# A change to a kernel

A Trainium2 kernel in raw Bass. Each change is traced through the code before it is run; then its result is given, and at the end why.

## The inputs

From the reference program:

~~~python
kernel_name = 'mk_flamingo_gated_d2_seqx_r4_f0cb65'
~~~

The reference program's inputs, by name, type and shape:

~~~text
x: float32 [16, 100, 256]
ctx_1024: float32 [16, 361, 256]
mask_Bx1xSxS2_bk1: bool [16, 1, 100, 361]
g_xattn: float32 [2]
g_ffn: float32 [2]
L0_xattn_Wq: float32 [256, 256]
L0_xattn_bq: float32 [256]
L0_xattn_Wk: float32 [256, 256]
L0_xattn_bk: float32 [256]
L0_xattn_Wv: float32 [256, 256]
L0_xattn_bv: float32 [256]
L0_xattn_Wo: float32 [256, 256]
L0_xattn_bo: float32 [256]
L0_ffn_W_gate_router: float32 [256, 8]
L0_ffn_expert_bias: float32 [8]
L0_ffn_Wg: float32 [8, 256, 192]
L0_ffn_Wu: float32 [8, 256, 192]
L0_ffn_Wd: float32 [8, 192, 256]
L0_ffn_Wg_s: float32 [256, 192]
L0_ffn_Wu_s: float32 [256, 192]
L0_ffn_Wd_s: float32 [192, 256]
L1_xattn_W_q: float32 [256, 256]
L1_xattn_W_k: float32 [256, 256]
L1_xattn_W_v: float32 [256, 256]
L1_xattn_W_o: float32 [256, 256]
L1_xattn_b_o: float32 [256]
L1_ffn_gate_W: float32 [8, 256]
L1_ffn_gate_b: float32 [8]
L1_ffn_wi_W: float32 [1024, 256]
L1_ffn_wi_b: float32 [1024]
L1_ffn_wo_W: float32 [256, 1024]
L1_ffn_wo_b: float32 [256]
L1_ffn_lora_A: float32 [8, 4, 256]
L1_ffn_lora_B: float32 [8, 1024, 4]
~~~

## The kernel

This version passes the check below. Parts that the changes do not touch are left out, as marked.

~~~python
import concourse.bass as bass
from concourse import mybir
from contextlib import ExitStack
F32 = mybir.dt.float32
F32R = mybir.dt.float32r
BF16 = mybir.dt.bfloat16
U8 = mybir.dt.uint8
U32 = mybir.dt.uint32
ALU = mybir.AluOpType
ACT = mybir.ActivationFunctionType
AX = mybir.AxisListType
B, S, S2, D, H = 16, 100, 361, 256, 16
HD = D // H
P = 128
KT = D // P
HH = H // KT
GB = 4
NG = B // GB
# ... lines 19 to 45 left out
NPIECE = 3
# ... lines 47 to 52 left out
def build(nc, io, out):
    ctx = ExitStack()
    with ctx:
# ... lines 56 to 59 left out
        def dram(name, shape, dt):
            return nc.dram_tensor(name, shape, dt, kind="Internal").ap()
        ps = ctx.enter_context(nc.psum_tensor("ps", [P, 8, 512], F32))
        x_sb = sb("x_sb", [S, B, D])
        ident = sb("ident", [P, P])
        iota8 = sb("iota8", [S, E])
        w_attn = [{n: sb(f"w{n}{l}", [P, KT, D]) for n in "qko"} for l in range(2)]
        bq4 = [sb(f"bq4_{l}", [P, KT]) for l in range(2)]
        bk = [sb(f"bk_{l}", [P, KT]) for l in range(2)]
        bvT = sb("bvT", [P, KT])
        gbo = [sb(f"gbo{l}", [S, D]) for l in range(2)]
        bo_b = [sb(f"bo_b{l}", [S, D]) for l in range(2)]
        gates = sb("gates", [P, 4])
# ... lines 73 to 77 left out
        xn = sb("xn", [S, GB, D])
        xT = sb("xT", [P, KT, B * S])
# ... lines 80 to 87 left out
        s_const = sem("const_loaded")
        s_x = [sem(f"x_or_router_weights_loaded{g}") for g in range(NG)]
        s_wbc = s_x
        s_wa = [{n: sem(f"attn{l}_w{n}") for n in "kqvo"} for l in range(2)]
# ... lines 92 to 94 left out
        s_gates = sem("gates_ready")
        s_bo = sem("output_biases_folded")
        s_xg = sem("gated_output_bias_added")
        s_wg = sem("router_and_gate_weights_loaded")
        Q0, F0, Q1, F1N = range(4)
        GE = NG - 1
        NBANKS = ((6, 6, 6, 6), (2, 2, 2, 6), (6, 6, 6, 6), (2, 2, 2, 6))
        LBANK = (4, 5, 4, 6)
        PARTS = ((0, GE), (GE, NG))
        LORA_RUNS = ((0, 1), (1, GE), (GE, NG))
        NORM_AT = (6, 8, 10)
        sn = {n: sem(f"norm_{n}") for n in ("stat", "mv", "veps", "rstd", "xn", "xnT", "xT")}
        sq = [{n: sem(f"q_{n}{u}") for n in ("ready", "q1", "rest1", "q2", "q3", "stored")} for u in range(2)]
        JQ = NG // 2
        AN = ("k_ready", "k1", "k_rest1", "k2", "k3", "v_ready", "v_copied", "bias", "biasT", "s_ready", "max",
              "mhi", "msplit", "mT", "mp", "sT", "exp", "pv", "o_copied", "oT", "rec", "on", "onT", "onT_copied", "wo", "x")
# ... lines 111 to 126 left out
        T = {}
        def overlay(place, *groups):
            base, end = nc.sbuf_base, nc.sbuf_base
            for group in groups:
                with ExitStack() as scope:
                    for name, shape, dt in group:
                        T[name] = scope.enter_context(nc.sbuf_tensor(name, shape, dt))
# ... lines 134 to 144 left out
        overlay("weight_place",
                [("Wg", [P, KT, FTOT], F32), ("Wu", [P, KT, FTOT], F32), ("Wd", [P, NFT0, D], F32)],
                [("Wgl", [P, KT, FTOT], F32R), ("Wul", [P, KT, FTOT], F32R), ("Wdl", [P, NFT0, D], F32R)],
                [("wiT", [P, KT, F1], F32), ("woT", [P, NFT1, D], F32), ("BT", [LROWS, F1], F32)],
                [("wil", [P, KT, F1], F32R), ("wol", [P, NFT1, D], F32R)])
# ... lines 150 to 152 left out
        overlay("stack_place",
# ... lines 154 to 157 left out
                + [("oT_sb", [P, HQ * S], F32), ("onv", [S, D], F32), ("onT", [P, KT, S], F32)],
                [(f"hhi{p}", [P, GT], F32R) for p in range(2)]
                + [("Wgh", [P, KT, FTOT], F32R), ("Wuh", [P, KT, FTOT], F32R), ("Wdh", [P, NFT0, D], F32R)],
                [(f"hhi{p}_place", [P, GT], F32) for p in range(2)]
                + [("wih", [P, KT, F1], F32R), ("BTs", [LROWS, F1], F32R), ("woh", [P, NFT1, D], F32R),
# ... lines 163 to 172 left out
        rTs, oT_sb, onv, onT = (T[n] for n in ("rTs", "oT_sb", "onv", "onT"))
        overlay("context_place",
                [(f"cT{p}", [P, KT, NKT * P], F32) for p in range(2)] + [(f"wv{l}", [P, KT, D], F32) for l in range(2)],
                [(f"cTl{p}", [P, KT, NKT * P], F32R) for p in range(2)] + [(f"wvl{l}", [P, KT, D], F32R) for l in range(2)])
        cT, cTl = ([T[f"{n}{p}"] for p in range(2)] for n in ("cT", "cTl"))
        cTh = [asb(f"cTh{p}", [P, KT, NKT * P], F32R) for p in range(2)]
        wvh = asb("wvh", [P, KT, D], F32R)
        wvl = [T[f"wvl{l}"] for l in range(2)]
        for l in range(2):
            w_attn[l]["v"] = T[f"wv{l}"]
# ... lines 183 to 197 left out
        wsel = asb("wsel", [S, B, E])
        wsum = asb("wsum", [S, B])
        wrec = asb("wrec", [S, B])
        wtok = asb("wtok", [S, B, E])
        sg = [asb(f"sg{p}", [P, GT]) for p in range(2)]
        WgA = asb("WgA", [P, KT, GA])
        gb_b = asb("gb_b", [S, E1])
        wib = asb("wib", [P, NFT1])
        wob = asb("wob", [P, KT])
        rm = T["rm"]
        EARLY = ([(Wgh[:, k, :], Wg[:, k, :], Wgl[:, k, :]) for k in range(KT)],
                 [(wih[:, :, :], wiT[:, :, :], wil[:, :, :]), (BTs[:, :], BT[:, :], BTs[2 * LR:, :])])
        def bc(ap, shape):
            return ap.to_broadcast(shape)
        def tile_rows0(i):
            return F - P if i == 1 else P
        def scaled(i):
# ... lines 215 to 221 stand in the diff
        START = 1
        def v_parts(l, n):
            return START + l * (B + 1) + n + 2
        def ctx_width(l, n):
            return NKT * P if l == 0 and isinstance(n, int) and n < 2 else S2
        COUNTED = [sc_hi, sc_lo] + [v for d in (sn, *sq, sa[0], s0, sa[1], s1) for v in d.values()]
        block = ctx.enter_context(nc.Block())
        @block.sync
        def _(sp):
            def ctx_load(l, n, p, fresh):
                a, d = sa[l], sd
                if not fresh:
                    sp.wait_ge(a["v_ready"], START + 2 * (n - 1))
                    sp.sem_inc(s_held, 1)
                sp.dma_start(cT[p][:, :, 0:S2], io["ctxT"][n]).then_inc(d["ctx"][p], 16)
            def mask_load(n, p, fresh):
                if not fresh:
                    sp.wait_ge(sa[0]["biasT"], START + n - 1)
                    sp.sem_inc(s_held, 1)
                sp.dma_start(masku[p][:, :], io["mask"][n]).then_inc(s_mask[p], 16)
                sp.dma_start(maskTu[p][:, :, :], io["maskT"][n]).then_inc(s_mask[p], 16)
# ... lines 243 to 269 left out
                hs = slice(half * HH, (half + 1) * HH)
                sp.dma_start(QS[p][0:SROWS, hs, :],
                             scr_q[:, :, :, bass.ds(n * S, S)].rearrange("j k (d h) n -> (j k d) h n", h=H)[:, hs]).then_inc(sd["kload"][half][p], 16)
            def q_store(l, g, parts=range(NPIECE)):
                u = g % 2
                q = sq[u]
                for r in range(NST):
                    if QPART[r] not in parts:
                        continue
                    if QPART[r] == 0:
                        sp.wait_ge(q["q1"], START + KT * (l * JQ + g // 2 + 1))
                    elif QPART[r] == 1:
                        sp.wait_ge(q["q2"], START + l * JQ + g // 2 + 1)
                    else:
                        sp.wait_ge(q["q3"], START + l * JQ + g // 2 + 1)
                    sp.dma_start(scr_q[r, :, :, g * GT:(g + 1) * GT].rearrange("k p n -> p k n"),
                                 qp[u][:, QPART[r], :, :]).then_inc(q["stored"], 16)
            def x_load(g):
# ... lines 288 to 298 stand in the diff
                sp.dma_start(wob[:, :], io["L1_ffn_wo_b"]).then_inc(s_const, 16)
            def expert_up(e, w):
                dst, src, loaded = ((Wg, "L0_ffn_Wg", s_wg), (Wu, "L0_ffn_Wu", s_wf[0]))[w]
                sp.dma_start(dst[:, :, bass.ds(F + e * F, F)], io[src][e].rearrange("(k p) f -> p k f", p=P)).then_inc(loaded, 16)
            def expert_down(j):
                rows = io["L0_ffn_Wd"].rearrange("e f d -> (e f) d")[bass.ds(j * P, P)]
                sp.dma_start(Wd[:, bass.ds(2 + j, 1), :], rows.rearrange("(t p) d -> p t d", p=P)).then_inc(s_wf[0], 16)
            def shared_weights():
                sp.dma_start(Wr[:, :, :], io["L0_ffn_W_gate_router"].rearrange("(k p) e -> p k e", p=P)).then_inc(s_wg, 16)
                sp.dma_start(Wg[:, :, 0:F], io["L0_ffn_Wg_s"].rearrange("(k p) f -> p k f", p=P)).then_inc(s_wg, 16)
                sp.dma_start(Wu[:, :, 0:F], io["L0_ffn_Wu_s"].rearrange("(k p) f -> p k f", p=P)).then_inc(s_wf[0], 16)
                sp.dma_start(Wd[:, 0, :], io["L0_ffn_Wd_s"][0:P]).then_inc(s_wf[0], 16)
                sp.dma_start(Wd[0:F - P, 1, :], io["L0_ffn_Wd_s"][P:F]).then_inc(s_wf[0], 16)
            def later_weights():
                for n in "kqvo":
                    sp.dma_start(w_attn[1][n][:, :, :], io[f"L1_xattn_W_{n}"].rearrange("(k p) n -> p k n", p=P)).then_inc(s_wa[1][n], 16)
                sp.dma_start(WgA[:, :, 0:E1 * R1], io["loraAT"].rearrange("(k p) n -> p k n", p=P)).then_inc(s_wf[1], 16)
                sp.dma_start(WgA[:, :, E1 * R1:GA], io["gateT"].rearrange("(k p) n -> p k n", p=P)).then_inc(s_wf[1], 16)
                sp.dma_start(wib[:, :], io["L1_ffn_wi_b"]).then_inc(s_wf[1], 16)
# ... lines 318 to 339 left out
            def attn(l):
                if l == 1:
                    sp.wait_ge(sa[0]["x"], START + B)
                ctx_load(l, 0, 0, True)
                if l == 0:
                    x_load(0)
                    x_load(1)
                ctx_load(l, 1, 1, True)
                if l == 0:
                    mask_load(0, 0, True)
                    x_load(2)
                    x_load(3)
                    mask_load(1, 1, True)
                    sp.wait_ge(s_started, 3)
                else:
                    sp.wait_ge(s0["y"], START + NFT0 * NG)
                    sp.wait_ge(s_ones, 32)
                    for p in range(2):
                        sp.dma_start(KS[p][SROWS:KSROWS, :], scr_ones).then_inc(s_rows, 16)
# ... lines 359 to 367 stand in the diff
                ctx_load(l, 2, 0, False)
                k_store(l, 1, 1, l * IB)
                q_store(l, 1)
                for half in range(2):
                    k_load(l, 1, 1, l * IB, half, True)
                    q_load(l, 1, 1, half)
                if l == 0:
                    small_vectors()
                    sp.wait_ge(s_vones, NKEPT)
                    sp.dma_start(KS[0][SROWS:KSROWS, :], KS[1][SROWS:KSROWS, :]).then_inc(s_rows, 16)
                    sp.dma_start(KS[0][0:SROWS, H * S2:], KS[1][0:SROWS, H * S2:]).then_inc(s_rows, 16)
                    sp.dma_start(scr_ones, KS[1][SROWS:KSROWS, :]).then_inc(s_ones, 16)
                    sp.dma_start(scr_pad, KS[1][0:SROWS, H * S2:]).then_inc(s_ones, 16)
                k_store(l, 2, 0, 1 + l * IB)
                max_load(l, 0, 0)
                q_store(l, 2)
                if l == 0:
                    mask_load(2, 0, False)
                q_store(l, 3)
# ... lines 387 to 407 left out
            def load_router(g):
                for j in range(E // 2):
                    e = slice(2 * j, 2 * j + 2)
                    sp.dma_start(wbc[:, e, :], scr_w[e, bass.ds(g * GT, GT)].partition_broadcast(P)).then_inc(s_wbc[j], 16)
# ... lines 412 to 426 left out
        def _(pool):
# ... lines 428 to 432 left out
            def norm(p, g):
                t = slice(g * GB, (g + 1) * GB)
                pool.wait_ge(sn["mv"], START + B * p + GB * (g + 1))
                nc.gpsimd.tensor_scalar(var_eps[:, t], mean_var[:, t, 1], EPS, None, ALU.add).then_inc(sn["veps"], 1)
                pool.wait_ge(sn["veps"], START + NG * p + g + 1)
                nc.gpsimd.tensor_tensor(rstd[:, t], var_eps[:, t], neg_half[:, t], ALU.pow).then_inc(sn["rstd"], 1)
# ... lines 439 to 456 left out
            def add_bias(l, g):
                pool.wait_ge(s_bo, 5)
                pool.wait_ge(sn["xn"], START + B * 2 * l + GB * (g + 1))
                t = slice(g * GB, (g + 1) * GB)
                nc.gpsimd.tensor_tensor(x_sb[:, t, :], x_sb[:, t, :], bc(gbo[l][:, :].unsqueeze(1), [S, GB, D]),
                                        ALU.add).then_inc(s_xg, 1)
            def attn(l):
# ... lines 464 to 468 left out
                if l == 0:
                    norm(Q0, 0)
                    for p in range(2):
                        nc.gpsimd.memset(V1[p][:, :, :, :], 1.0).then_inc(s_vones, 1)
                    norm(Q0, 1)
                    k3(l, 0)
                    split_q(0)
                    norm(Q0, 2)
# ... lines 477 to 479 left out
                    norm(Q0, 3)
                    pool.wait_ge(sn["rstd"], START + NG * (Q0 + 1))
# ... lines 482 to 490 left out
                else:
# ... lines 492 to 497 left out
                    norm(Q1, GE)
# ... lines 499 to 517 left out
                for g in range(GE):
# ... lines 519 to 521 left out
            norm(F0, GE)
            def scale_hidden(g, last):
                for i in range(2, NFT0):
# ... lines 525 to 540 left out
                                                ALU.mult).then_inc(s0["h"], 1)
                    if last and i + 3 in NORM_AT:
                        pool.wait_ge(s0["h"], START + scaled(NFT0 - 1) * g + scaled(i))
                        norm(Q1, NORM_AT.index(i + 3))
                        pool.wait_ge(sn["rstd"], START + NG * Q1 + NORM_AT.index(i + 3) + 1)
            with pool.Fori(0, NG - 1) as g:
                scale_hidden(g, False)
            scale_hidden(NG - 1, True)
            attn(1)
            pool.wait_ge(sa[1]["x"], START + B)
            norm(F1N, GE)
        @block.scalar
        def _(act):
            w0 = [w_attn[0][n] for n in "kqvo"]
            act.dma_start(w0[0][:, :, :], io["L0_xattn_Wk"].rearrange("(k p) n -> p k n", p=P)).then_inc(s_wa[0]["k"], 16)
            act.dma_start(bk[0][:, :], io["L0_xattn_bk"]).then_inc(s_bias, 16)
            act.dma_start(bq4[0][:, :], io["L0_xattn_bq"]).then_inc(s_bias, 16)
            act.dma_start(ident[:, :], io["ident"]).then_inc(s_ident, 16)
# ... lines 559 to 564 stand in the diff
            def norm(p, g):
                act.wait_ge(sn["xnT"], START + GB + B * p + GB * (g + 1))
                bank = NBANKS[p][g]
                nc.scalar.activation(xT[:, :, g * GT:(g + 1) * GT], ps[:, bank:bank + KT, 0:GT], ACT.Copy).then_inc(sn["xT"], 1)
            def scale_q(l):
                act.wait_ge(s_wa[l]["q"], 16)
                nc.scalar.activation(w_attn[l]["q"][:, :, :], w_attn[l]["q"][:, :, :], ACT.Copy, scale=SCALE).then_inc(s_wq[l], 1)
            def q_first(l, g):
                u, j = g % 2, g // 2
                q = sq[u]
                act.wait_ge(q["stored"], START + 16 * NST * (l * JQ + j))
                for m in range(KT):
                    act.wait_ge(q["ready"], START + KT * (l * JQ + j) + m + 1)
                    nc.scalar.activation(qp[u][:, 0, m, :], ps[:, QBANK[g] + m, 0:GT], ACT.Identity,
                                         bias=bq4[l][:, m:m + 1]).then_inc(q["q1"], 1)
            def q_second(l, g):
                u, j = g % 2, g // 2
# ... lines 582 to 592 left out
            def split_first(l):
                act.wait_ge(s_wa[l]["v"], 16)
                nc.scalar.activation(wvh[:, :, :], w_attn[l]["v"][:, :, :], ACT.Copy).then_inc(sc_hi, 1)
# ... lines 596 to 606 left out
            def v_copy(l, n, p, part):
# ... lines 608 to 612 left out
                else:
                    nc.scalar.activation(V1[p][0:KROWS[2], 2, :, 0:HD],
                                         ps[0:KROWS[2], 5, 0:D].rearrange("p (h e) -> p h e", h=H), ACT.Copy).then_inc(a["v_copied"], 1)
# ... lines 616 to 619 left out
            def copy_on(l, b):
                a = sa[l]
                act.wait_ge(a["onT"], START + b + 1)
                nc.scalar.activation(onT[:, :, :], ps[:, 7, 0:KT * S], ACT.Copy).then_inc(a["onT_copied"], 1)
# ... lines 624 to 666 left out
            def attn(l):
# ... lines 668 to 672 left out
                if l == 0:
                    norm(Q0, 0)
                k_first(l, 0, 1, None)
                k_second(l, 0)
                q_first(l, 0)
                q_second(l, 0)
                if l == 0:
                    act.wait_ge(s_setup, NSETUP)
                    split_first(0)
                    norm(Q0, 1)
                for m in range(KT):
                    k_first(l, 1, m, (0, l * IB + 1))
                q_first(l, 1)
                k_second(l, 1)
                q_second(l, 1)
                if l == 0:
                    act.wait_ge(s_vones, 2)
                for part in range(2):
                    v_copy(l, 0, 0, part)
# ... lines 692 to 697 stand in the diff
                    k_first(l, 2, m, (1, l * IB + 1))
# ... lines 699 to 707 stand in the diff
                q_second(l, 2)
                q_first(l, 3)
                q_second(l, 3)
                step(l, 0, 0, l * IB, False, True, True, True)
                step(l, 1, 1, l * IB, True, True, True, True)
                with act.Fori(1, B // 2 - 2) as i:
                    for u in range(2):
                        step(l, 2 * i + u, u, i + l * IB, True, True, True, True)
                for b in range(B - 4, B):
                    if b == B - 1:
                        if l == 0:
                            act.wait_ge(s_wg, 16 * NWG)
                        else:
                            act.wait_ge(s_wf[1], 16 * (5 + LPROD))
                        high(ffn[l], *EARLY[l][0][:2])
                    step(l, b, b % 2, b // 2 + l * IB, True, b + 3 < B, b + 2 < B, b + 1 < B)
                norm(2 * l + 1, 2)
# ... lines 725 to 733 left out
                if l == 0:
                    high(s0, Wuh[:, 1, :], Wu[:, 1, :])
                    tokens_high(s0, 0, "u", NFT0)
            def high(s, dst, src):
                nc.scalar.activation(dst, src, ACT.Copy).then_inc(s["whi"], 1)
            def tokens_high(s, g, ups, count):
                act.wait_ge(s[ups], START + count * g)
                nc.scalar.activation(xh[:, :, :], xT[:, :, bass.ds(g * GT, GT)], ACT.Copy).then_inc(s["xh"], 1)
            ffn = (s0, s1)
            attn(0)
            def scores(part):
                b0, b1 = (g * GB for g in PARTS[part])
                act.wait_ge(s0["lg"], START + part + 1)
                nc.scalar.activation(sc[:, b0:b1, :], ps[0:S, 6 + part, 0:(b1 - b0) * E], ACT.Sigmoid).then_inc(s0["sc"], 1)
            def copy_router(part):
                g0, g1 = PARTS[part]
                act.wait_ge(s0["wT"], START + part + 1)
# ... lines 751 to 756 stand in the diff
            def hidden_high(i, g):
                rows = tile_rows0(i)
                act.wait_ge(s0["y"], START + NFT0 * g + max(i - 1, 0))
                if i < 2:
                    act.wait_ge(s0["gu"], START + NFT0 * g + i + 1)
                else:
                    act.wait_ge(s0["h"], START + scaled(NFT0 - 1) * g + scaled(i))
                nc.scalar.activation(hhi[i % 2][0:rows, :], hh[i % 2][0:rows, :], ACT.Copy).then_inc(s0["hi"], 1)
            def group0(g, first, last):
                for i in range(NFT0):
                    rows = tile_rows0(i)
                    act.wait_ge(s0["g"], START + NFT0 * g + i + 1)
                    act.wait_ge(s0["gu"], START + NFT0 * g + max(i - 1, 0))
                    nc.scalar.activation(sg[i % 2][0:rows, :], ps[0:rows, i % 2, 0:GT], ACT.Silu).then_inc(s0["silu"], 1)
                    if first and i == 1:
                        copy_router(0)
                    if i > 0:
                        hidden_high(i - 1, g)
                    if first and i == 5:
                        norm(F0, GE)
                    if first and i == 7:
                        copy_logits(0, GE)
# ... lines 779 to 797 left out
            act.dma_start(wiT[:, :, :], io["wiT"].rearrange("(k p) n -> p k n", p=P)).then_inc(s_wf[1], 16)
            act.dma_start(woT[:, :, :], io["woT"].rearrange("(t p) n -> p t n", p=P)).then_inc(s_wf[1], 16)
            for r in range(LPROD):
                act.dma_start(BT[r * LR:(r + 1) * LR, :], io["loraBT"]).then_inc(s_wf[1], 16)
            attn(1)
            high(s1, woh[:, :, :], woT[:, :, :])
            def copy_lora(run):
                g0, g1 = LORA_RUNS[run]
                act.wait_ge(s1["rT"], START + (2 if g0 == GE else 1))
# ... lines 807 to 810 left out
            def group1(g, first, last):
                for i in range(NFT1):
# ... lines 813 to 817 left out
                    if first and i == 4:
                        norm(F1N, GE)
                    if first and i == 5:
                        copy_logits(1, GE)
# ... lines 822 to 834 left out
        def _(dve):
# ... lines 836 to 840 left out
            def stats(p, b, done, count):
                dve.wait_ge(done, START + count)
                dve.sem_inc(s_held, 1)
                nc.vector.bn_stats(stat[:, b, :], x_sb[:, b, :]).then_inc(sn["stat"], 1)
            def stats_end(p, b0, b1):
                dve.wait_ge(sn["stat"], START + B * p + b1)
                for b in range(b0, b1):
                    nc.vector.bn_aggr(mean_var[:, b, :], stat[:, b, :]).then_inc(sn["mv"], 1)
            def norm(p, g):
                dve.wait_ge(sn["rstd"], START + NG * p + g + 1)
                if p > 0:
                    dve.wait_ge((sa[0], s0, sa[1])[p - 1]["x"], START + GB * (g + 1))
                for t in range(GB):
                    b = g * GB + t
                    dve.wait_ge(sn["xnT"], START + B * p + b + 1)
                    nc.vector.tensor_scalar(xn[:, t, :], x_sb[:, b, :], mean_var[:, b, 0:1], rstd[:, b:b + 1],
                                            ALU.subtract, ALU.mult).then_inc(sn["xn"], 1)
# ... lines 858 to 865 left out
            def pick(r, n, base, b0, b1):
# ... lines 867 to 878 left out
                for j in range(n):
                    nc.vector.tensor_tensor(oh[:, j, bs, :], bc(iota8[:, :].unsqueeze(1), sh), bc(ixf[:, bs, j:j + 1], sh),
                                            ALU.is_equal).then_inc(r, 1)
            def route(part):
# ... lines 883 to 886 left out
                nc.vector.tensor_tensor(bsc[:, bs, :], sc[:, bs, :], bc(ebias[:, :].unsqueeze(1), sh), ALU.add).then_inc(r, 1)
# ... lines 888 to 899 left out
                nc.vector.tensor_tensor(wtok[:, bs, :], wsel[:, bs, :], bc(wrec[:, bs].unsqueeze(2), sh), ALU.mult).then_inc(r, 1)
            def choose(part):
# ... lines 902 to 906 left out
                nc.vector.tensor_tensor(bsc[:, b0:b1, :], lg[:, :, E1 * R1:GA],
                                        bc(gb_b[:, :].unsqueeze(1), [S, nb, E1]), ALU.add).then_inc(r, 1)
                pick(r, 1, base, b0, b1)
                dve.wait_ge(r, START + base + 5)
                for t in range(b0, b1):
                    x = nc.vector.tensor_tensor(rm[:, t, :].rearrange("s (c e r) -> s c e r", c=LPROD, r=R1),
                                                bc(lg[:, t - b0, 0:LR].rearrange("s (e r) -> s e r", r=R1).unsqueeze(1),
                                                   [S, LPROD, E1, R1]),
                                                bc(oh[:, 0, t, :].unsqueeze(1).unsqueeze(3), [S, LPROD, E1, R1]), ALU.mult)
# ... lines 916 to 923 left out
            def wv_low(l):
                dve.wait_ge(sc_hi, v_parts(l, -1))
                nc.vector.tensor_tensor(wvl[l][:, :, :], w_attn[l]["v"][:, :, :], wvh[:, :, :].bitcast(F32),
# ... lines 927 to 966 left out
            def divide(l, b):
# ... lines 968 to 972 left out
                dve.wait_ge(a["onT"], START + b)
                nc.vector.tensor_tensor(onv[:, :].rearrange("q (h e) -> q h e", h=H), o[:, :, 0:HD],
                                        bc(rec[:, :].unsqueeze(2), [S, H, HD]), ALU.mult).then_inc(a["on"], 1)
            def add_attention(l, b):
                a = sa[l]
                dve.wait_ge(a["wo"], START + b + 1)
                nc.vector.scalar_tensor_tensor(x_sb[:, b, :], ps[0:S, 7, D:2 * D], gates[0:S, l:l + 1], x_sb[:, b, :],
                                               ALU.mult, ALU.add).then_inc(a["x"], 1)
            def fold_biases():
                dve.wait_ge(s_bo, 2)
                nc.vector.tensor_tensor(gbo[0][:, :], ps[0:S, 7, D:2 * D], bo_b[0][:, :], ALU.add).then_inc(s_bo, 1)
                dve.wait_ge(s_bo, 3)
                nc.vector.tensor_scalar(gbo[0][:, :], gbo[0][:, :], gates[0:S, 0:1], None, ALU.mult).then_inc(s_bo, 1)
                nc.vector.tensor_scalar(gbo[1][:, :], bo_b[1][:, :], gates[0:S, 1:2], None, ALU.mult).then_inc(s_bo, 1)
# ... lines 987 to 995 left out
                if has_b:
                    maxima(l, b + 1, 1 - u, 9, H, SBANKS)
                    split_max(l, b + 1)
                if has_k:
                    k_rest(l, b + 3, 0)
                if has_2:
                    ctx_low(l, b + 2, u)
                if has_k:
                    k_rest(l, b + 3, 1)
                if has_o:
                    stats(2 * l + 1, b - 1, sa[l]["x"], b)
            def attn(l):
                if l == 0:
                    stats_x(0)
                    norm(Q0, 0)
                    k_rest(l, 0, 0)
                    stats_x(1)
# ... lines 1013 to 1018 stand in the diff
                    for m in range(KT):
                        k_rest(l, 0, m)
                    ctx_low(1, 0, 0)
                    q_rest(l, 0)
                if l == 0:
                    stats_x(2)
                for m in range(KT):
                    k_rest(l, 1, m)
                q_rest(l, 1)
                if l == 0:
                    norm(Q0, 2)
                ctx_low(l, 1, 1)
# ... lines 1031 to 1036 stand in the diff
                k_rest(l, 2, 1)
# ... lines 1038 to 1050 stand in the diff
                with dve.Fori(1, B // 2 - 2) as i:
                    for u in range(2):
                        step(l, 2 * i + u, u, i + l * IB, True, True, True, True)
                for b in range(B - 4, B):
                    if b == B - 1:
                        norm(2 * l + 1, 0)
                    step(l, b, b % 2, b // 2 + l * IB, True, b + 3 < B, b + 2 < B, b + 1 < B)
                    if b == B - 3:
                        stats_end(2 * l + 1, 0, GE * GB)
                norm(2 * l + 1, 1)
                norm(2 * l + 1, 2)
                for j, (wh, w, wl) in enumerate(EARLY[l]):
                    r = slice(2 * LR, LROWS) if l == 1 and j == 1 else slice(0, P)
                    low((s0, s1)[l], j + 1, wl, w[r], wh[r])
                stats_end(2 * l + 1, GE * GB, B - 1)
                divide(l, B - 1)
                if l == 0:
                    low(s0, KT + 1, Wul[:, 0, :], Wu[:, 0, :], Wuh[:, 0, :])
# ... lines 1069 to 1076 left out
            def stats_x(g):
                dve.wait_ge(s_x[g], 16)
                for b in range(g * GB, (g + 1) * GB):
                    nc.vector.bn_stats(stat[:, b, :], x_sb[:, b, :]).then_inc(sn["stat"], 1)
                stats_end(Q0, g * GB, (g + 1) * GB)
            for c in COUNTED[1::3]:
                dve.sem_inc(c, START)
            dve.sem_inc(s_started, 1)
            dve.wait_ge(s_started, 3)
            def low(s, whole, dst, src, hi):
                dve.wait_ge(s["whi"], START + whole)
                nc.vector.tensor_tensor(dst, src, hi.bitcast(F32), ALU.subtract).then_inc(s["wlo"], 1)
            def tokens_low(s, g):
                dve.wait_ge(s["xh"], START + g + 1)
                dve.sem_inc(s_held, 1)
                nc.vector.tensor_tensor(xl[:, :, :], xT[:, :, bass.ds(g * GT, GT)], xh[:, :, :].bitcast(F32),
                                        ALU.subtract).then_inc(s["xl"], 1)
            def hidden_low(s, i, count, rows):
                dve.wait_ge(s["hi"], START + count + i + 1)
                nc.vector.tensor_tensor(hlo[i % 2][0:rows, :], hh[i % 2][0:rows, :], hhi[i % 2][0:rows, :].bitcast(F32),
# ... lines 1097 to 1102 stand in the diff
                    b = g * GB + t
                    dve.wait_ge(s["yT"], START + KT * g + t // 2 + 1)
                    nc.vector.scalar_tensor_tensor(x_sb[:, b, :], ps[0:S, 6 + t // 2, (t % 2) * D:(t % 2 + 1) * D],
                                                   gates[0:S, 2 + l:3 + l], x_sb[:, b, :],
                                                   ALU.mult, ALU.add).then_inc(s["x"], 1)
                if l == 0:
                    for t in range(GB):
                        stats(Q1, g * GB + t, s["x"], g * GB + t + 1)
            def group0(g, first, last):
                for i in range(NFT0):
                    rows = tile_rows0(i)
                    dve.wait_ge(s0["silu"], START + NFT0 * g + i + 1)
                    dve.wait_ge(s0["u"], START + NFT0 * g + i + 1)
                    if i < 2:
                        dve.wait_ge(s0["y"], START + NFT0 * g)
                        dst = hh[i % 2]
                    else:
# ... lines 1120 to 1132 left out
                    if first and i == 3:
                        norm(F0, GE)
# ... lines 1135 to 1157 left out
            def group1(g, first, last):
                for i in range(NFT1):
# ... lines 1160 to 1162 left out
                    if first and i == 1:
                        norm(F1N, GE)
# ... lines 1165 to 1168 left out
                if not last:
                    tokens_low(s1, g + 1)
                if last:
                    residual(s1, 1, g)
            group1(0, True, False)
            with dve.Fori(1, NG - 1) as g:
                group1(g, False, False)
            group1(NG - 1, False, True)
        @block.tensor
        def _(pe):
            mm = nc.tensor.matmul
            def split_mm(dst, w_parts, x_parts, first, last):
                for j, (wp, xp) in enumerate(((0, 0), (0, 1), (1, 0))):
                    x = mm(dst, w_parts[wp], x_parts[xp], start=first and j == 0, stop=last and j == 2)
                return x
            def norm(p, g):
                banks = NBANKS[p]
# ... lines 1186 to 1191 stand in the diff
                        x = nc.tensor.transpose(ps[:, banks[g] + k, t * S:(t + 1) * S],
                                                xn[:, t, k * P:(k + 1) * P], ident[0:S, 0:S])
                    x.then_inc(sn["xnT"], 1)
            def project_q(l, g, m):
                q = sq[g % 2]
                if m == 0:
                    pe.wait_ge(sn["xT"], START + NG * 2 * l + (NG if g == 2 else g + 1))
                    if g == 3:
                        pe.wait_ge(sq[0]["rest1"], START + KT * JQ * (l + 1))
                for k in range(KT):
                    x = mm(ps[:, QBANK[g] + m, 0:GT], w_attn[l]["q"][:, k, m * P:(m + 1) * P],
                           xT[:, k, g * GT:(g + 1) * GT], start=k == 0, stop=k == KT - 1)
                x.then_inc(q["ready"], 1)
            def logits(l, g):
                s, w, n = ((s0, Wr, E), (s1, WgA, GA))[l]
                if g == 0 and l == 0:
                    pe.wait_ge(s_wg, 16 * NWG)
                elif g == 0:
                    pe.wait_ge(s_wf[1], 16 * (5 + LPROD))
                pe.wait_ge(sn["xT"], START + NG * (2 * l + 1) + g + 1)
# ... lines 1212 to 1215 left out
                for k in range(KT):
                    x = mm(ps[0:n, LBANK[g], 0:GT], w[:, k, :], xT[:, k, g * GT:(g + 1) * GT], start=k == 0, stop=k == KT - 1)
# ... lines 1218 to 1226 left out
            def project_k(l, n, p, idx, m, ks=range(KT)):
# ... lines 1228 to 1236 left out
                for k in ks:
                    x = mm(ps[:, 4 + m, 0:S2], w_attn[l]["k"][:, k, m * P:(m + 1) * P], cT[p][:, k, 0:S2],
# ... lines 1239 to 1241 left out
            def project_v(l, n, p, t, k, last_k):
# ... lines 1243 to 1251 left out
                x = split_mm(ps[:, 4 + t // 2, (t % 2) * D:(t % 2 + 1) * D], (cTh[p][:, k, rows], cTl[p][:, k, rows]),
# ... lines 1253 to 1255 left out
            def score(l, n, p, h, banks):
# ... lines 1257 to 1259 left out
                mm(ps[0:S, banks[h % len(banks)], 0:S2], QS[p][0:SROWS, h, :], KS[p][0:SROWS, h * S2:(h + 1) * S2],
# ... lines 1261 to 1268 left out
            def score_T(l, b, p, hg, t):
# ... lines 1270 to 1273 left out
                if l == 0:
                    rows = KROWS[t]
                    mm(dst, ident_bf[0:rows, :], bc(biasT[p][0:rows, t, :].unsqueeze(1), [rows, HQ, S]),
                       start=True, stop=False)
                for j in range(HQ):
                    h = HQ * hg + j
                    x = mm(ps[:, c % 2, j * S:(j + 1) * S], KS[p][:, h * S2 + t * P:h * S2 + (t + 1) * P], QS[p][:, h, :],
                           start=l == 1, stop=l == 1 or j == HQ - 1)
                x.then_inc(a["sT"], 1)
            def weigh(l, b, p, hg):
                a = sa[l]
                for t in range(NKT):
                    pe.wait_ge(a["exp"], START + NKT * NHG * b + hg * NKT + t + 1 + 2)
                    for j in range(HQ):
                        x = mm(ps[32 * j:32 * j + HD + 1, 6, hg * S:(hg + 1) * S], V1[p][0:KROWS[t], t, HQ * hg + j, :],
# ... lines 1289 to 1298 left out
            def turn_on(l, b):
# ... lines 1300 to 1303 left out
                x.then_inc(a["onT"], 1)
            def project_o(l, b):
                a = sa[l]
                pe.wait_ge(a["onT_copied"], START + b + 1)
                for k in range(KT):
                    x = mm(ps[0:S, 7, D:2 * D], onT[:, k, :], w_attn[l]["o"][:, k, :], start=k == 0, stop=k == KT - 1)
# ... lines 1310 to 1375 left out
            def attn(l):
                pe.wait_ge(s_wa[l]["k"], 16)
                def keys(n, p, idx):
                    for m in range(KT):
                        project_k(l, n, p, idx, m)
                def values(n, p, tiles):
                    for t in tiles:
                        for k in range(KT):
                            project_v(l, n, p, t, k, n + 1)
                def queries(g):
                    for m in range(KT):
                        project_q(l, g, m)
                project_k(l, 0, 0, l * IB, 0)
                if l == 0:
                    pe.wait_ge(s_setup, NSETUP)
                    norm(Q0, 0)
                project_k(l, 0, 0, l * IB, 1)
                pe.wait_ge(s_wq[l], 2 - l)
                queries(0)
                keys(1, 1, l * IB)
                if l == 0:
# ... lines 1397 to 1405 stand in the diff
                    pe.wait_ge(sq[u]["rest1"], START + KT * (l * JQ + 1))
                for h in range(H):
                    if h % HH == 0:
                        pe.wait_ge(sd["kload"][h // HH][0], 16 * KLOADS * (l * IB + 1))
                    score(l, 0, 0, h, SBANKS0)
                    if h in K2_AT:
                        project_k(l, 2, 0, 1 + l * IB, K2_AT.index(h))
                    if h == N3_AT:
                        norm(2 * l, GE)
                    if h in Q2_AT:
                        project_q(l, 2, Q2_AT.index(h))
                values(1, 1, range(2))
                turn_max(l, 0, None, 0)
                values(1, 1, range(2, NKT))
# ... lines 1420 to 1430 stand in the diff
                if l == 0:
                    pe.wait_ge(s_gates, 1)
                step(l, 0, 0, l * IB, False, True, True, True)
                step(l, 1, 1, l * IB, True, True, True, True)
                with pe.Fori(1, B // 2 - 2) as i:
                    for u in range(2):
                        step(l, 2 * i + u, u, i + l * IB, True, True, True, True)
                for b in range(B - 4, B):
                    step(l, b, b % 2, b // 2 + l * IB, True, b + 3 < B, b + 2 < B, b + 1 < B)
                turn_o(l, B - 1, B - 1)
                turn_on(l, B - 1)
                logits(l, 2)
                project_o(l, B - 1)
                turn_logits(l, 0)
            def turn_y(s, g, copies):
                pe.wait_ge(s["y_copied"], START + copies * (g + 1))
                pe.wait_ge(s["x"], START + GB * g)
                for t in range(GB):
                    for k in range(KT):
                        x = nc.tensor.transpose(ps[0:S, 6 + t // 2, (t % 2) * D + k * P:(t % 2) * D + (k + 1) * P],
# ... lines 1451 to 1457 left out
            pe.sem_inc(sn["xnT"], GB)
# ... lines 1459 to 1490 left out
            def group0(g, first, last):
                for i in range(NFT0):
# ... lines 1493 to 1500 left out
                    if first and i == 5:
                        norm(F0, GE)
                    if first and i == 7:
                        logits(0, GE)
# ... lines 1505 to 1521 left out
                if last:
                    pe.wait_ge(sn["xT"], START + NG * Q1 + GE)
# ... lines 1524 to 1545 left out
            def lora1(i, g):
                cols, tok = slice(i * P, (i + 1) * P), bass.ds(g * GT, GT)
                mm(ps[:, i % 2, 0:GT], BTs[:, cols], rTs[:, tok], start=False, stop=True).then_inc(s1["h_ready"], 1)
# ... lines 1549 to 1557 left out
            def group1(g, first, last):
# ... lines 1559 to 1565 left out
                for i in range(2 if first else 0, NFT1):
# ... lines 1567 to 1571 left out
                    if first and i == 4:
                        norm(F1N, GE)
                    if first and i == 5:
                        logits(1, GE)
# ... lines 1576 to 1594 left out
_DIRECT = ["x", "g_xattn", "g_ffn", "L0_xattn_Wv", "L0_xattn_Wo", "L0_xattn_bo",
           "L0_ffn_W_gate_router", "L0_ffn_expert_bias", "L0_ffn_Wg", "L0_ffn_Wu", "L0_ffn_Wd", "L0_ffn_Wg_s",
           "L0_ffn_Wu_s", "L0_ffn_Wd_s", "L1_xattn_W_v", "L1_xattn_W_o", "L1_xattn_b_o", "L1_ffn_gate_b",
           "L1_ffn_wi_b", "L1_ffn_wo_b"]
def kernel(**inputs):
# ... lines 1600 to 1608 left out
    lay["L0_xattn_bv"] = a["L0_xattn_bv"]
    for n in ("L0_xattn_bq", "L0_xattn_bk", "L0_xattn_bv"):
# ... lines 1611 to 1620 left out
    lay["loraAT"] = a["L1_ffn_lora_A"].reshape(E1 * R1, D).T
# ... lines 1622 to 1626 left out
    arrays, io = {}, {}
    for n, v in lay.items():
        v = np.ascontiguousarray(v)
        arrays[f"in_{n}"] = v
        io[n] = nc.dram_tensor(f"in_{n}", v.shape, mybir.dt.from_np(v.dtype), kind="ExternalInput").ap()
    out = nc.dram_tensor("out", (B, S, D), F32, kind="ExternalOutput").ap()
    build(nc, io, out)
    r = run_bass_kernel_spmd(nc, [arrays], core_ids=[0])
    return r.results[0]["out"]
~~~

## The check

Each version is built for the chip and then run in the instruction-level simulator with its race detector on. The run must end, and the outputs must be finite and agree with the reference within bounds. A version can fail by a data race, a semaphore race, a deadlock, NaN or inf, wrong values, a read of memory that it has not written, or a refusal by the build. The simulator fills memory that was never written with NaN and refuses most reads of bytes that still belong to an earlier tile.

## Change 1, to the kernel above

~~~diff
--- before.py
+++ after.py
@@ -215,7 +215,8 @@
             return sum(1 + (t * P // F != (t * P + P - 1) // F) for t in range(i - 1))
         def tile_col0(i):
             return i * P if i < 2 else F + (i - 2) * P
-        NCONST = 16 * 9
+        NCONST = 16 * 4
+        NOUT = (16 * 6, 16)
         NSETUP = 6
         NKEPT = 4
         s_held = sem("held_waits")
@@ -288,11 +289,6 @@
                 sp.dma_start(x_sb[:, g * GB:(g + 1) * GB, :],
                              io["x"][g * GB:(g + 1) * GB].rearrange("b s d -> s b d")).then_inc(s_x[g], 16)
             def small_vectors():
-                sp.dma_start(bvT[:, :], io["L0_xattn_bv"]).then_inc(s_const, 16)
-                sp.dma_start(bo_b[0][:, :], io["L0_xattn_bo"].partition_broadcast(S)).then_inc(s_const, 16)
-                sp.dma_start(bo_b[1][:, :], io["L1_xattn_b_o"].partition_broadcast(S)).then_inc(s_const, 16)
-                sp.dma_start(gates[:, 0:2], io["g_xattn"].partition_broadcast(P)).then_inc(s_const, 16)
-                sp.dma_start(gates[:, 2:4], io["g_ffn"].partition_broadcast(P)).then_inc(s_const, 16)
                 sp.dma_start(iota8[:, :], io["iota8"].partition_broadcast(S)).then_inc(s_const, 16)
                 sp.dma_start(ebias[:, :], io["L0_ffn_expert_bias"].partition_broadcast(S)).then_inc(s_const, 16)
                 sp.dma_start(gb_b[:, :], io["L1_ffn_gate_b"].partition_broadcast(S)).then_inc(s_const, 16)
@@ -359,9 +355,9 @@
                         sp.dma_start(KS[p][0:SROWS, H * S2:], scr_pad).then_inc(s_rows, 16)
                 k_store(l, 0, 0, l * IB)
                 q_store(l, 0, (0, 1))
+                q_store(l, 0, (2,))
                 for half in range(2):
                     k_load(l, 0, 0, l * IB, half, True)
-                q_store(l, 0, (2,))
                 sp.wait_ge(sq[0]["stored"], START + 16 * NST * (l * JQ + 1))
                 for half in range(2):
                     q_load(l, 0, 0, half)
@@ -559,6 +555,11 @@
             act.dma_start(w0[1][:, :, :], io["L0_xattn_Wq"].rearrange("(k p) n -> p k n", p=P)).then_inc(s_wa[0]["q"], 16)
             act.dma_start(w0[2][:, :, :], io["L0_xattn_Wv"].rearrange("(k p) n -> p k n", p=P)).then_inc(s_wa[0]["v"], 16)
             act.dma_start(w0[3][:, :, :], io["L0_xattn_Wo"].rearrange("(k p) n -> p k n", p=P)).then_inc(s_wa[0]["o"], 16)
+            act.dma_start(bvT[:, :], io["L0_xattn_bv"]).then_inc(s_wa[0]["o"], 16)
+            act.dma_start(bo_b[0][:, :], io["L0_xattn_bo"].partition_broadcast(S)).then_inc(s_wa[0]["o"], 16)
+            act.dma_start(bo_b[1][:, :], io["L1_xattn_b_o"].partition_broadcast(S)).then_inc(s_wa[0]["o"], 16)
+            act.dma_start(gates[:, 0:2], io["g_xattn"].partition_broadcast(P)).then_inc(s_wa[0]["o"], 16)
+            act.dma_start(gates[:, 2:4], io["g_ffn"].partition_broadcast(P)).then_inc(s_wa[0]["o"], 16)
             act.wait_ge(s_started, 3)
             act.wait_ge(s_bias, 32)
             nc.scalar.activation(bq4[0][:, :], bq4[0][:, :], ACT.Copy, scale=SCALE).then_inc(s_wq[0], 1)
@@ -692,6 +693,8 @@
                 if l == 0:
                     norm(Q0, 2)
                     ctx_high(0, 1, 1, 0)
+                    act.wait_ge(s_wa[0]["o"], NOUT[0])
+                    nc.scalar.activation(gates[:, :], gates[:, :], ACT.Tanh).then_inc(s_gates, 1)
                     act.wait_ge(s_ident, 16)
                     nc.scalar.activation(ident_bf[:, :], ident[:, :], ACT.Copy).then_inc(s_gates, 1)
                 for m in range(KT):
@@ -699,9 +702,6 @@
                 norm(2 * l, GE)
                 k_second(l, 2)
                 q_first(l, 2)
-                if l == 0:
-                    act.wait_ge(s_const, NCONST)
-                    nc.scalar.activation(gates[:, :], gates[:, :], ACT.Tanh).then_inc(s_gates, 1)
                 copy_max(l, 0, (1, IB) if l else None, 0)
                 act.wait_ge(s_gates, 2)
                 nc.scalar.activation(ahead[:, :], gates[:, 0:1], ACT.Exp)
@@ -751,6 +751,7 @@
                 nc.scalar.activation(wT[:, g0 * GT:g1 * GT].rearrange("e (g n) -> e g n", n=GT), ps[0:E, 4 + g0:4 + g1, 0:GT],
                                      ACT.Copy).then_inc(s0["wT_copied"], 1)
             scores(0)
+            act.wait_ge(s_const, NCONST)
             act.wait_ge(sa[0]["x"], START + B)
             for rows, t in ((P, slice(0, 1)), (F - P, slice(1, 2)), (P, slice(2, NFT0))):
                 high(s0, Wdh[0:rows, t, :], Wd[0:rows, t, :])
@@ -1013,6 +1014,8 @@
                     k_rest(l, 0, 1)
                     q_rest(l, 0)
                     norm(Q0, 1)
+                    dve.wait_ge(s_wa[0]["o"], NOUT[0])
+                    nc.vector.tensor_copy(onT[:, :, :], bc(bvT[:, :].unsqueeze(2), [P, KT, S])).then_inc(s_bo, 1)
                     wv_low(0)
                     ctx_low(0, 0, 0)
                 else:
@@ -1031,6 +1034,9 @@
                 if l == 0:
                     stats_x(3)
                 norm(2 * l, GE)
+                if l == 0:
+                    dve.wait_ge(s_gates, 2)
+                    fold_biases()
                 maxima(l, 0, 0, 0, 6, SBANKS0)
                 k_rest(l, 2, 0)
                 maxima(l, 0, 0, 6, 9, SBANKS0)
@@ -1038,13 +1044,7 @@
                 maxima(l, 0, 0, 9, H, SBANKS0)
                 split_max(l, 0)
                 q_rest(l, 2)
-                if l == 0:
-                    dve.wait_ge(s_const, NCONST)
-                    nc.vector.tensor_copy(onT[:, :, :], bc(bvT[:, :].unsqueeze(2), [P, KT, S])).then_inc(s_bo, 1)
                 q_rest(l, 3)
-                if l == 0:
-                    dve.wait_ge(s_gates, 2)
-                    fold_biases()
                 step(l, 0, 0, l * IB, False, True, True, True)
                 dve.wait_ge(s_xg, NG * (l + 1))
                 step(l, 1, 1, l * IB, True, True, True, True)
@@ -1097,6 +1097,7 @@
                                         ALU.subtract).then_inc(s["lo"], 1)
             attn(0)
             dve.wait_ge(sa[0]["x"], START + B)
+            dve.wait_ge(s_const, NCONST)
             route(0)
             def residual(s, l, g):
                 for t in range(GB):
@@ -1186,6 +1187,8 @@
                 before = [j for j in range(g) if banks[j] == banks[g]]
                 if before:
                     pe.wait_ge(sn["xT"], START + NG * p + before[-1] + 1)
+                if p == Q0 and g == GE:
+                    pe.wait_ge(s_bo, 3)
                 for t in range(GB):
                     pe.wait_ge(sn["xn"], START + B * p + GB * g + t + 1)
                     for k in range(KT):
@@ -1397,9 +1400,14 @@
                     norm(Q0, 1)
                 queries(1)
                 values(0, 0, range(NKT))
+                pe.wait_ge(s_wa[l]["o"], NOUT[l])
                 if l == 0:
                     norm(Q0, 2)
-                pe.wait_ge(s_wa[l]["o"], 16)
+                    pe.wait_ge(s_bo, 1)
+                    pe.wait_ge(sn["xT"], START + 3)
+                    for k in range(KT):
+                        x = mm(ps[0:S, 7, D:2 * D], onT[:, k, :], w_attn[0]["o"][:, k, :], start=k == 0, stop=k == KT - 1)
+                    x.then_inc(s_bo, 1)
                 pe.sem_inc(sa[l]["exp"], 2)
                 pe.sem_inc(sa[l]["pv"], NHG)
                 for u in range(2):
@@ -1420,11 +1428,6 @@
                 queries(3)
                 for u in range(2):
                     pe.wait_ge(sq[u]["rest1"], START + KT * JQ * (l + 1))
-                if l == 0:
-                    pe.wait_ge(s_bo, 1)
-                    for k in range(KT):
-                        x = mm(ps[0:S, 7, D:2 * D], onT[:, k, :], w_attn[0]["o"][:, k, :], start=k == 0, stop=k == KT - 1)
-                    x.then_inc(s_bo, 1)
                 pe.wait_ge(s_rows, 32 if l == 0 else 32 + 64)
                 if l == 1:
                     pe.wait_ge(s_vones, NKEPT + 2)
~~~

### Trace

1. The diff, in order.
 - NCONST falls from 16*9 to 16*4, and NOUT = (96, 16) is new.
 - small_vectors (SP) loses five loads: bvT, bo_b[0], bo_b[1], gates[:, 0:2] and gates[:, 2:4].
 - q_store(l, 0, (2,)) moves ahead of the two k_load calls.
 - ACT issues the five loads behind Wo on s_wa[0]["o"].
 - Tanh on gates moves before the ident_bf copy and waits o >= NOUT[0]. Its old place is removed.
 - ACT waits s_const after scores(0).
 - The DVE copy bvT -> onT moves after norm(Q0, 1).
 - fold_biases moves after norm(2*l, GE), and the old blocks go.
 - DVE waits s_const before route(0).
 - PE norm(Q0, GE) waits s_bo >= 3.
 - PE waits o >= NOUT[l], and the bias matmul into bank 7, columns 256:512, moves before the score loop with waits s_bo >= 1 and xT >= START + 3. The old matmul goes.

2. Do the constants match the increments? small_vectors keeps iota8, ebias, gb_b and wob, so 4 * 16 = 64 = NCONST. On "o" for layer 0 there are Wo plus five loads, 6 * 16 = 96 = NOUT[0]. For layer 1, later_weights issues one load per name, 16 = NOUT[1]. The Trainium skill, on DMA, warns that an intermediate value of a semaphore shared by several DMAs says nothing about which bytes have landed. All printed waits on "o" for layer 0 ask for the full 96, so every load has landed. No other wait on it is printed.

3. Who reads the four remaining constants before a wait? iota8 is read in pick and ebias in route, both on DVE and reached from route(0), which now stands after dve.wait_ge(s_const, NCONST). gb_b is read in choose, later on DVE. wob belongs to the layer 1 FFN, and its reader is in left-out lines; ACT and DVE have both waited by then. SP issues small_vectors in attn(0) without needing ACT to pass scores(0), so the new waits add no cycle.

4. Moved q_store. Could q["q3"] >= START + 1 depend on k_load of image 0? On Pool, k3(0, 0) and then split_q(0) come before norm(Q0, 2). Their inputs are projections (PE project_k, queries(0)), ACT k_first, k_second, q_first and q_second, and DVE k_rest and q_rest(0). The first consumer of kload is the PE score loop, after queries(1) and values(0, 0). Layer 1 has the same PE order; its Pool lines 492 to 497 are left out. The store reads qp after q3, and k_load touches other DRAM. SP only issues the loads later; nothing printed closes a ring.

5. ACT loads. They are issued before act.wait_ge(s_started, 3), so they wait on nothing. HWDGE from ACT takes plain copies, and a broadcast source is legal. Destinations are separate sb tensors that nothing writes earlier in the printed lines.

6. Swapped order on s_gates. Formerly count 1 meant ident_bf was written; now it means Tanh. PE still has "pe.wait_ge(s_gates, 1)" before step, and score_T reads ident_bf. Is that read unordered? PE runs norm(2 * l, GE) at h == N3_AT in the score loop, and for p == 0, g == 3 it waits s_bo >= 3.
 Increments of s_bo are: DVE copy (1), PE matmul (2), then the gbo[0] add (3), which sits behind "dve.wait_ge(s_gates, 2)". The value 3 thus implies both ACT operations completed, and the PE steps come later in the same queue. The weak count is covered by that chain. The ACT Exp and the DVE fold ask for 2 themselves.

7. s_bo values, by hand. PE's wait for 1 can only be met by the DVE copy, because the matmul's own increment follows that wait. fold_biases waits 2, which needs copy and matmul; the add makes 3. It waits 3, then the scale of gbo[0] makes 4 and gbo[1] makes 5. Pool add_bias waits 5. Each value has one history, so no wait can be met by different increments.

8. Bank 7. NBANKS[Q0] is 6 for all groups, so norm writes bank 6 for k = 0 and bank 7 for k = 1, columns 0:400; this overlaps the bias output 256:512.
 - Before: the ACT copy of group 2 raises xT to START + 3 when done, and PE waits for that, so the read is over.
 - After: transposes of group 3 wait s_bo >= 3, which fires when the DVE add has finished reading bank 7.
 - Between: project_k uses banks 4 and 5. project_q for g == 2 waits xT >= START + NG, so it comes after group 3. Scores use SBANKS0, whose definition is left out; a score in bank 7 before N3_AT would also be overwritten by group 3's transposes, whose printed waits in the old code (xT, xn) do not cover a maxima read. No printed line places one there.
 The matmul starts with start=k == 0, so old has_written bits do not matter.

9. Does the new PE wait make a ring? DVE norm(Q0, 3) for b = 12..15 waits xnT >= 14..17. xnT holds START + GB = 5 plus 12 increments of groups 0 to 2, so 17 suffices. DVE therefore reaches fold_biases without PE's group 3. It needs s_gates = 2: ACT gets there after norm(Q0, 2), fed by PE norm(Q0, 2), which precedes the bias matmul. It needs s_bo = 2: the matmul waits s_bo 1 (DVE after norm(Q0, 1)) and xT = 4 (ACT norm(Q0, 2), reached after v_copy of values(0, 0), already issued on PE).
 The maxima that free score banks follow fold on DVE, but fold needs nothing from the score loop. ACT norm(Q0, 3) stands after the s_gates increments. No cycle appears.

10. The early DVE wait for o >= 96 depends on DMAs alone. wv_low and ctx_low follow it, and PE values(0, 0) merely starts later.

11. onT. DVE writes it under s_bo 1, PE reads it, and ACT copy_on overwrites it only after a["onT"] from turn_on, which is later on PE than the matmul. PE MATMULs complete in program order per the Trainium skill's TensorE page. The overlay groups that share its bytes hold FFN parts used later. The broadcast copy is the same instruction as before with its bvT load waited for.

12. gates and gbo. Both halves of gates are covered by 96 before Tanh. bo_b is covered for fold by DVE's own earlier wait. Pool add_bias still waits xn for its group, so the DVE normalisation has read x_sb before the in-place add; running earlier changes nothing there.

13. Removed PE wait for s_bo after queries(3): did it carry another order? The two rest1 waits beside it stay, and bank 7 was already released by s_bo >= 3. Layer 1 runs the same stretch with no such wait.

14. Weighing: no fault is found. The riskiest access is PE's ident_bf read behind s_gates >= 1, closed by "pe.wait_ge(s_bo, 3)" together with "dve.wait_ge(s_gates, 2)". Next is bank 7, closed by the xT wait and the same s_bo wait. What remains open is SBANKS0 and the hidden Pool lines of layer 1. The forecast is that this version passes.

Verdict before the run: it passes the check (chance of passing: 85 in 100).

### Result

The version passed the check.

## Why change 1 passed

A near version failed with a semaphore race:

~~~text
SemaphoreRace: The program ends on core 0 but no engine of the core is ordered after these semaphore increments. Wait for each on core 0 before the program ends (a plain Pool drain also waits for Pool's own DMAs):
  semaphore $103 const_loaded: SP (I-129) (incremented it to 16), SP (I-130) (incremented it to 32), SP (I-131) (incremented it to 48), SP (I-132) (incremented it to 64)
~~~

From that version to this one:

~~~diff
--- before.py
+++ after.py
@@ -752,4 +752,5 @@
                                      ACT.Copy).then_inc(s0["wT_copied"], 1)
             scores(0)
+            act.wait_ge(s_const, NCONST)
             act.wait_ge(sa[0]["x"], START + B)
             for rows, t in ((P, slice(0, 1)), (F - P, slice(1, 2)), (P, slice(2, NFT0))):
@@ -1097,4 +1098,5 @@
             attn(0)
             dve.wait_ge(sa[0]["x"], START + B)
+            dve.wait_ge(s_const, NCONST)
             route(0)
             def residual(s, l, g):
~~~

The most exposed place is the shrunken `s_const`. The change removes every old wait on it: the ACT one before Tanh and the DVE one before the `bvT` copy. Four loads still increment it (`iota8`, `ebias`, `gb_b`, `wob`), 4 * 16 = 64, which equals `NCONST = 16 * 4`.

The near version differs only by lacking the two `wait_ge(s_const, NCONST)` lines, on ACT after `scores(0)` and on DVE before `route(0)`. Its message names `const_loaded` with SP's four increments, to 16, 32, 48 and 64, and says no engine is ordered after them when the program ends. The deciding rule comes from that message: some engine must be ordered after every load's increment before the end. No run of a version with only one of the two waits is shown.

The DVE wait also orders data. `pick` reads `iota8`, `route` reads `ebias` and `choose` reads `gb_b`, all after it on DVE. The Trainium skill's DMA page says a load has landed only at the full count of its semaphore. The near version's message names no unordered reads.

The five moved loads are safe for the same reason: `s_wa[0]["o"]` receives 6 * 16 = 96, and all three printed layer 0 waits ask for `NOUT[0]`.

On a chip. No chip run of this version is shown, and a pass in the simulator leaves that open.

The trace in hindsight. The forecast was right. Step 3 decided it: it pairs the four remaining constants with the new DVE and ACT waits, though it never states the end-of-program rule that the near version broke. Step 2 supplies the counts 64, 96 and 16, which recount correctly. Steps 6 to 9 also recount: `s_bo` runs 1 to 5, `xT` reaches 4, and `xnT` reaches 17.



Step 4 rested on the left-out body of `k_load` and on hidden Pool lines. Step 8 left `SBANKS0` open, step 9 passed over the left-out Pool lines before `norm(Q0, 3)`, and step 11 relied on a partly printed overlay. The pass settles these for the simulator only.

To carry over. When loads move from one semaphore to another and their waits move too, recount both semaphores and check that the loads left behind still have a full-count wait, before their first reader and before the program ends.
